# A change to a kernel

A Trainium2 kernel in raw Bass. Each change is traced through the code before it is run; then its result is given, and at the end why.

## The inputs

From the reference program:

~~~python
kernel_name = 'mk_decoder_preln_d1_seqx_r8_259a26'
~~~

The reference program's inputs, by name, type and shape:

~~~text
x: float32 [32, 64, 256]
ctx_2048: float32 [32, 64, 256]
L0_attn_Wq: float32 [256, 256]
L0_attn_Wk: float32 [256, 256]
L0_attn_Wv: float32 [256, 256]
L0_attn_Wo: float32 [256, 256]
L0_xattn_Wq: float32 [256, 256]
L0_xattn_bq: float32 [256]
L0_xattn_Wkv: float32 [256, 512]
L0_xattn_bkv: float32 [512]
L0_xattn_Wp: float32 [256, 256]
L0_xattn_bp: float32 [256]
L0_ffn_gate: float32 [8, 256]
L0_ffn_expert_bias: float32 [8]
L0_ffn_w1: float32 [8, 128, 256]
L0_ffn_w2: float32 [8, 256, 128]
L0_ffn_w3: float32 [8, 128, 256]
L0_ffn_shared_w1: float32 [128, 256]
L0_ffn_shared_w2: float32 [256, 128]
L0_ffn_shared_w3: float32 [128, 256]
~~~

## The kernel

This version passes the check below. Parts that the changes do not touch are left out, as marked.

~~~python
from contextlib import ExitStack
import numpy as np
import concourse.bass as bass
from concourse import mybir
F32 = mybir.dt.float32
BF16 = mybir.dt.bfloat16
F16 = mybir.dt.float16
U16 = mybir.dt.uint16
ALU = mybir.AluOpType
ACT = mybir.ActivationFunctionType
AX = mybir.AxisListType
P = 128
D = 256
C = D // P
# ... lines 15 to 29 left out
LN255 = float(np.log(255.0))
# ... lines 31 to 33 left out
class Tile:
    def __init__(self, idx):
        self.idx, self.par = idx, idx % 2
# ... lines 37 to 40 left out
    def exists(self):
        return 0 <= self.idx < T
    def count(self, n, extra=0):
        return self.idx * n + extra
    def due(self, n, extra=0):
        return self.idx * n + extra if self.idx * n + extra > 0 else None
    def pairs(self, n, extra=0):
        return self.idx // 2 * n + extra
# ... lines 49 to 51 left out
def layer_kernel(nc, a):
    with ExitStack() as ctx:
        def sb(name, shape, dt=F32):
            return ctx.enter_context(nc.sbuf_tensor(name, shape, dt))
        def sem(name):
            return ctx.enter_context(nc.semaphore(name))
        ident = sb("ident", [P, P])
        ident_bf = sb("ident_bf", [P, P], BF16)
        ident_f16 = sb("ident_f16", [P, P], F16)
        rope_cos = sb("rope_cos", [P, HD])
        rope_sin = sb("rope_sin", [P, HD])
        ones_row = sb("ones_row", [1, P])
        minus_half = sb("minus_half", [P, 1])
        earlier = sb("earlier", [P, E, E])
        w_qkv = sb("w_qkv", [P, C, 3 * D])
        w_o = sb("w_o", [P, C, D])
        w_xq = sb("w_xq", [P, C, D])
        b_xq = sb("b_xq", [1, D])
        early = sb("early", [P, 4 * D])
        w_kv = early[:].rearrange("p (c n) -> p c n", c=C)
# ... lines 72 to 78 stand in the diff
        w_s3 = sb("w_s3", [P, C, F])
        w_s2 = sb("w_s2", [F, D])
        w_1 = sb("w_1", [P, E, C, F], BF16)
        w_3 = sb("w_3", [P, E, C, F], BF16)
        w_2 = sb("w_2", [F, E, D], BF16)
        v_max = sb("v_max", [P, C])
        v_scale = sb("v_scale", [P, C])
        v_inv = sb("v_inv", [P, C])
        k_max = sb("k_max", [P, 2 * H])
        k_scale = sb("k_scale", [P, 2 * H])
        k_inv = sb("k_inv", [P, 2 * H])
# ... lines 90 to 110 left out
        x_in = sb("x_in", [P, 2, D])
        x_one = sb("x_one", [P, 2, D])
        x_two = sb("x_two", [P, D])
# ... lines 114 to 134 left out
        ho_t = sb("ho_t", [P, C, P])
# ... lines 136 to 143 left out
        xo_t = sb("xo_t", [P, C, P])
# ... lines 145 to 160 left out
        bank = {n: ctx.enter_context(nc.psum_tensor(f"ps_{n}", [P, 512], F32)) for n in (5, 6, 7)}
        bank_bf = {n: bank[n][:, :].bitcast(BF16) for n in bank}
# ... lines 163 to 165 left out
        w_loaded = sem("w_loaded")
# ... lines 167 to 191 left out
        x_loaded = [sem(f"x_loaded{i}") for i in range(2)]
        ln_stat = [sem(f"ln_stat{i}") for i in range(3)]
        ln_scaled = [sem(f"ln_scaled{i}") for i in range(3)]
        ln_done = [sem(f"ln_done{i}") for i in range(3)]
        ln_turned = [sem(f"ln_turned{i}") for i in range(3)]
        ln_kept = [sem(f"ln_kept{i}") for i in range(3)]
        qkv_made = sem("qkv_made")
        qkv_kept = sem("qkv_kept")
        rope_done = sem("rope_done")
        multiplied = sem("multiplied")
        fold_done = sem("fold_done")
        reduced = sem("reduced")
        hs_shift = sem("hs_shift")
        hs_exped = sem("hs_exped")
        hs_summed = sem("hs_summed")
        ho_done = sem("ho_done")
        ho_turned = sem("ho_turned")
# ... lines 209 to 215 stand in the diff
        q_kept = sem("q_kept")
        rows_cleared = sem("rows_cleared")
        sum_inverted = sem("sum_inverted")
        sum_spread = sem("sum_spread")
        sum_turned = sem("sum_turned")
        xo_kept = sem("xo_kept")
        xo_done = sem("xo_done")
        xo_projected = sem("xo_projected")
        two_done = sem("two_done")
        gate_made = sem("gate_made")
        shared_made = sem("shared_made")
# ... lines 227 to 238 left out
        out_done = sem("out_done")
        stored = sem("stored")
        settled = sem("settled")
# ... lines 242 to 247 left out
        def _(sp):
            def load_x(t):
                if (due := (t + -1).due(1)) is not None:
                    sp.wait_ge(one_done, due)
                    sp.sem_inc(settled, 1)
                sp.dma_start(x_in[:, t.par, :], a["x"][bass.ds(t.idx, 1)].rearrange("o p d -> (o p) d")
                             ).then_inc(x_loaded[t.par], 16)
            load_x(Tile(0))
            for buf, name in ((ident, "ident"), (w_qkv, "w_qkv"), (rope_cos, "rope_cos"), (rope_sin, "rope_sin")):
# ... lines 257 to 261 left out
            for buf, name in ((w_o, "w_o"), (w_xq, "w_xq"), (b_xq, "b_xq"), (w_p, "w_p"),
                              (b_p, "b_p"), (w_gate, "w_gate"), (b_expert, "b_expert"),
                              (earlier, "earlier"), (w_s1, "w_s1"), (w_s3, "w_s3"),
                              (w_s2, "w_s2")):
                sp.dma_start(buf[:], a[name]).then_inc(w_loaded, 16)
# ... lines 267 to 271 left out
            def store(t):
                sp.wait_ge(out_done, t.count(1, 1))
                sp.sem_inc(settled, 1)
                sp.dma_start(a["out"][bass.ds(t.idx, 1)].rearrange("o p d -> (o p) d"), x_out[:]
                             ).then_inc(stored, 16)
            def body(t):
                for h in range(H):
# ... lines 279 to 282 left out
                    if t.exists():
                        sp.wait_ge(prob_ready, t.count(H, h + 1))
                        sp.sem_inc(settled, 1)
                        if (due := t.due(H, h - RING + 1)) is not None:
                            sp.wait_ge(pv_done, due)
                            sp.sem_inc(settled, 1)
# ... lines 289 to 297 left out
        def _(pool):
            pool.memset(ones_row[:], 1.0).then_inc(const_made, 1)
# ... lines 300 to 302 left out
            def ln_scale(kind, t):
                pool.wait_ge(ln_stat[kind], t.count(2, 2))
                pool.sem_inc(settled, 1)
                if (due := t.due(1)) is not None:
                    pool.wait_ge(ln_done[kind], due)
                    pool.sem_inc(settled, 1)
                pool.tensor_scalar(var_eps[:, kind:kind + 1], mean_var[:, kind, 1:2], EPS, None, ALU.add
                    ).then_inc(ln_scaled[kind], 1)
                pool.wait_ge(ln_scaled[kind], t.count(3, 1))
                pool.sem_inc(settled, 1)
                pool.tensor_tensor(rstd[:, kind:kind + 1], var_eps[:, kind:kind + 1], minus_half[:],
                                   ALU.pow).then_inc(ln_scaled[kind], 1)
                pool.wait_ge(ln_scaled[kind], t.count(3, 2))
                pool.sem_inc(settled, 1)
# ... lines 317 to 326 stand in the diff
                pool.tensor_tensor(hs[:], hs[:], over(hs_max[:], H), ALU.subtract).then_inc(hs_shift, 1)
            def norm_ho(t):
                pool.wait_ge(reduced, t.count(8, 8))
                pool.sem_inc(settled, 1)
                pool.wait_ge(hs_summed, t.count(2, 2))
                pool.sem_inc(settled, 1)
                if (due := t.due(1)) is not None:
                    pool.wait_ge(ho_turned, due)
                    pool.sem_inc(settled, 1)
                pool.tensor_tensor(ho_n[:], ho[:], over(hs_inv[:], HD), ALU.mult).then_inc(ho_done, 1)
            def spread_sums(t):
                pool.wait_ge(sum_inverted, t.count(1, 1))
                pool.sem_inc(settled, 1)
                if (due := t.due(1)) is not None:
                    pool.wait_ge(sum_turned, due)
                    pool.sem_inc(settled, 1)
# ... lines 343 to 346 left out
            def choose(t):
                pool.wait_ge(gate_scored, t.count(2, 2))
                pool.sem_inc(settled, 1)
                for i in range(2):
                    if (due := t.due(EG)) is not None:
                        pool.wait_ge(routed_done[i], due)
                        pool.sem_inc(settled, 1)
# ... lines 354 to 356 left out
                pool.tensor_tensor(biased, sig, b_expert[:], ALU.add).then_inc(gate_chain, 1)
                pool.wait_ge(gate_chain, t.count(11, 1))
                pool.sem_inc(settled, 1)
                pool.tensor_tensor(ahead[:], others, mine, ALU.subtract).then_inc(gate_chain, 1)
                pool.wait_ge(gate_chain, t.count(11, 2))
                pool.sem_inc(settled, 1)
# ... lines 363 to 365 left out
                pool.sem_inc(settled, 1)
                pool.tensor_tensor(ties[:], ties[:], earlier[:], ALU.mult).then_inc(gate_chain, 1)
                pool.wait_ge(gate_chain, t.count(11, 5))
                pool.sem_inc(settled, 1)
                pool.tensor_tensor(beats[:], beats[:], ties[:], ALU.add).then_inc(gate_chain, 1)
                pool.wait_ge(gate_chain, t.count(11, 6))
                pool.sem_inc(settled, 1)
                pool.tensor_tensor(ties[:, :, 0:4], beats[:, :, 0:4], beats[:, :, 4:8], ALU.add
                    ).then_inc(gate_chain, 1)
                pool.wait_ge(gate_chain, t.count(11, 7))
                pool.sem_inc(settled, 1)
                pool.tensor_tensor(ties[:, :, 4:6], ties[:, :, 0:2], ties[:, :, 2:4], ALU.add
                    ).then_inc(gate_chain, 1)
                pool.wait_ge(gate_chain, t.count(11, 8))
                pool.sem_inc(settled, 1)
                pool.tensor_tensor(rank, ties[:, :, 4], ties[:, :, 5], ALU.add).then_inc(gate_chain, 1)
                pool.wait_ge(gate_chain, t.count(11, 9))
                pool.sem_inc(settled, 1)
                pool.tensor_scalar(rank, rank, 2.0, None, ALU.is_lt).then_inc(gate_chain, 1)
                pool.wait_ge(gate_chain, t.count(11, 10))
                pool.sem_inc(settled, 1)
                pool.tensor_tensor(routed_gate[:], rank, sig, ALU.mult).then_inc(gate_chain, 1)
            def rope(t):
                pool.wait_ge(qkv_kept, t.count(2, 1))
                pool.sem_inc(settled, 1)
                if (due := t.due(8)) is not None:
                    pool.wait_ge(multiplied, due)
                    pool.sem_inc(settled, 1)
# ... lines 394 to 401 left out
                pool.sem_inc(settled, 1)
                pool.tensor_tensor(qk_rot[:], qk_rot[:], qk_sin[:], ALU.add).then_inc(rope_done, 1)
            def multiply(i, t, a_, b_):
                if (due := t.due(12, FOLDED[i - 2] - (12 if i < 2 else 0))) is not None:
                    pool.wait_ge(fold_done, due)
                    pool.sem_inc(settled, 1)
                pool.tensor_tensor(product[:, i % 2], a_, b_, ALU.mult).then_inc(multiplied, 1)
            def fold(i, t):
                r = i % 2
                pool.wait_ge(multiplied, t.count(8, i + 1))
                pool.sem_inc(settled, 1)
                if (due := t.due(8, i - 1)) is not None:
                    pool.wait_ge(reduced, due)
                    pool.sem_inc(settled, 1)
                pool.tensor_tensor(folded[:, r], product[:, r, :, :, 0:HD // 2], product[:, r, :, :, HD // 2:HD],
                                   ALU.add).then_inc(fold_done, 1)
            def fold_more(i, t):
                r = i % 2
                pool.wait_ge(fold_done, t.count(12, FOLDED[i]))
                pool.sem_inc(settled, 1)
                pool.tensor_tensor(folded[:, r, :, :, 0:HD // 4], folded[:, r, :, :, 0:HD // 4],
                                   folded[:, r, :, :, HD // 4:HD // 2], ALU.add).then_inc(fold_done, 1)
            def score_products(j, t):
                if j == 0:
                    pool.wait_ge(rope_done, t.count(4, 4))
                    pool.sem_inc(settled, 1)
# ... lines 428 to 431 left out
            def value_products(j, t):
                if j == 0:
                    pool.wait_ge(hs_exped, t.count(1, 1))
                    pool.sem_inc(settled, 1)
                    pool.wait_ge(qkv_kept, t.count(2, 2))
                    pool.sem_inc(settled, 1)
# ... lines 438 to 440 left out
            def body(t):
# ... lines 442 to 464 left out
                    fold_more(0, a)
                if n.exists():
                    ln_scale(1, n)
                if a.exists():
                    fold_more(1, a)
                    score_products(2, a)
                    score_products(3, a)
                if m.exists():
                    choose(m)
                if a.exists():
                    fold(2, a)
# ... lines 476 to 483 stand in the diff
                    value_products(1, a)
                    fold(G, a)
                    fold(G + 1, a)
            def all_scores(t):
                for j in range(0, G, 2):
                    score_products(j, t)
                    score_products(j + 1, t)
                    for i in (j, j + 1):
                        fold(i, t)
                    for i in (j, j + 1):
                        fold_more(i, t)
# ... lines 495 to 500 left out
            value_products(0, first)
            value_products(1, first)
            fold(G, first)
            fold(G + 1, first)
            ln_scale(0, second)
            value_products(2, first)
            value_products(3, first)
            fold(G + 2, first)
            fold(G + 3, first)
            norm_ho(first)
            pool.wait_ge(k_chain, 6 * (T // 2))
# ... lines 512 to 519 stand in the diff
            value_products(0, second)
            value_products(1, second)
            fold(G, second)
            fold(G + 1, second)
            over_tiles(body)
        @block.scalar
        def _(act):
            act.wait_ge(qkv_loaded, 16 * 4)
            act.copy(ident_bf[:], ident[:]).then_inc(ident_cast, 1)
            act.copy(ident_f16[:], ident[:]).then_inc(ident_cast, 1)
            def keep_keys(t):
                act.wait_ge(k_turned, t + 1)
                act.copy(keys[:, :, P * t:P * t + P], ps_pv[:, :].bitcast(BF16).rearrange("p (a q) -> p a q", a=H // 2)
                         ).then_inc(keys_ready, 1)
            def high_part_of_keys(u):
# ... lines 535 to 540 left out
                act.copy(k_parts[:, r, :, :, 0, :].rearrange("p a h d -> p (a h) d"), k_deq[:, r]
                         ).then_inc(k_high, 1)
            def middle_part_of_keys(u):
                r = u % 2
                act.wait_ge(k_rested, u + 1)
                act.copy(k_parts[:, r, :, :, 1, :].rearrange("p a h d -> p (a h) d"), k_rest[:, r]
# ... lines 547 to 555 left out
                if u < T // 2:
                    bias_values(u)
                if 2 <= u:
                    keep_keys(2 * (u - 2) + 1)
                if u < T // 2:
                    high_part_of_keys(u)
                if 1 <= u <= T // 2:
                    middle_part_of_keys(u - 1)
            def keep_values(w):
                act.wait_ge(v_turned, w + 1)
                act.copy(values[:, 4 * w:4 * w + 4, :, 0::2, :].rearrange("p a g j d -> p (a g) j d"),
                         ps_score[:, w // 2, w % 2, :].bitcast(F16).rearrange("p (g j d) -> p g j d", j=2, d=HD)
# ... lines 568 to 573 stand in the diff
                               scale=rstd[:, kind:kind + 1]).then_inc(ln_done[kind], 1)
            def ln_keep(kind, t):
                act.wait_ge(ln_turned[kind], t.count(1, 1))
                if (due := t.due((2, 1, 1)[kind])) is not None:
                    act.wait_ge((qkv_made, xq_made, shared_made)[kind], due)
                act.copy(normed_t[:, kind].rearrange("p c q -> p (c q)"), bank[5][:, 0:D]).then_inc(ln_kept[kind], 1)
            def keep_qkv(i, t):
                act.wait_ge(qkv_made, t.count(2, i + 1))
                if i == 0:
                    if (due := t.due(4)) is not None:
                        act.wait_ge(rope_done, due)
                    act.copy(qk[:].rearrange("p h d -> p (h d)"), bank[6][:, :]).then_inc(qkv_kept, 1)
                else:
                    if (due := t.due(8)) is not None:
                        act.wait_ge(multiplied, due)
                    act.copy(v_tok[:].rearrange("p d h -> p h d"), heads(bank[7][:, 0:D])).then_inc(qkv_kept, 1)
# ... lines 590 to 596 left out
            def keep_ho(t):
                act.wait_ge(ho_turned, t.count(1, 1))
                if (due := t.due(1)) is not None:
                    act.wait_ge(ho_projected, due)
                act.copy(ho_t[:].rearrange("p c q -> p (c q)"), bank[5][:, 0:D]).then_inc(ho_kept, 1)
            def keep_queries(t):
# ... lines 603 to 607 left out
                for j in range(2):
                    rows = slice(P // 2 * j, P // 2 * j + P // 2)
                    act.copy(queries[rows, t.par, :, j, :], bank_bf[5][rows, :].rearrange("p (a q) -> p a q", q=P)
                             ).then_inc(q_kept, 1)
            def exp_head(h, t):
# ... lines 613 to 615 left out
                    act.wait_ge(prob_turned[s], due)
                if h == 2 and t.starts():
                    act.wait_ge(k_split, T // 2)
                if h == 0:
                    if (due := (t + -1).due(1)) is not None:
                        act.wait_ge(sum_inverted, due)
                act.activation(prob[:, s, :].bitcast(U16), score[:, s, :], ACT.Exp,
                               bias=exp_bias[:, s:s + 1], scale=-1.0,
                               accum_out=prob_sum[:, t.par, h:h + 1]).then_inc(prob_ready, 1)
            def keep_xo(t):
                act.wait_ge(pv_done, t.count(H, H))
# ... lines 627 to 632 stand in the diff
                    act.wait_ge(gate_scored, due)
                act.activation(gate_exp[:], bank[5][:, 0:E], ACT.Exp, scale=-1.0).then_inc(gate_exped, 1)
            def shared_tanhs(t):
                act.wait_ge(shared_made, t.count(1, 1))
                if (due := t.due(2)) is not None:
                    act.wait_ge(shared_chain, due)
                act.activation(shared_tanh[:], bank[7][:, 0:P], ACT.Tanh, scale=0.5).then_inc(shared_tanhed, 1)
            def route(i, t):
                act.wait_ge(gate_chain, t.count(11, 11))
                act.wait_ge(ln_done[2], t.count(1, 1))
                if (due := t.due(2)) is not None:
# ... lines 644 to 647 left out
            def keep_routed(i, t):
# ... lines 649 to 651 left out
                act.copy(routed_t[:, EG * i:EG * i + EG].rearrange("p e c q -> p (e c q)"), bank_bf[6 + i]
                         ).then_inc(routed_kept, 1)
            def hidden_tanh(i, t):
# ... lines 655 to 657 left out
                act.activation(tanh[:].rearrange("p e q -> p (e q)"), bank[(5, 7)[i]][:, :], ACT.Tanh, scale=0.5
                               ).then_inc(hidden_tanhed, 1)
            def body(t):
                a, n, m, o = t + 2, t + 1, t + -1, t + -2
                late = 2 if t.starts() else 0
                behind = late // 2
                for h in range(H):
# ... lines 665 to 667 left out
                        hidden_tanh(0, m)
                    if t.starts() and h == 2:
                        head_exp(n)
                    if a.exists():
                        if h == 1 + behind:
                            ln_apply(0, x_in[:, a.par, :], a)
                        if h == 2 + behind:
                            ln_keep(0, a)
                        if h == 4 + behind:
                            keep_qkv(0, a)
                        if h == 7:
# ... lines 679 to 686 stand in the diff
                        if h == 9:
                            ln_keep(2, m)
                        if h == 10:
                            gate_exponentials(m)
                    if n.exists():
                        if h == 10 + late:
                            ln_apply(1, x_one[:, n.par, :], n)
                        if h == 11 + late:
                            ln_keep(1, n)
                    if m.exists() and h == 12:
                        shared_tanhs(m)
# ... lines 698 to 701 left out
                    if n.exists() and h == 13 + late:
# ... lines 703 to 710 left out
            ln_apply(0, x_in[:, 0, :], first)
            ln_keep(0, first)
            keep_qkv(0, first)
            keep_qkv(1, first)
            act.wait_ge(kv_loaded, 16 * 3)
            for u in range(T // 2 + 2):
                if u == 4:
                    head_exp(first)
                if u == 7:
                    ln_apply(0, x_in[:, 1, :], second)
                if u == 8:
                    ln_keep(0, second)
                if u == 9:
                    keep_qkv(0, second)
# ... lines 725 to 730 stand in the diff
            keep_values(1)
            keep_values(2)
            keep_queries(first)
            keep_values(3)
            over_tiles(body)
        @block.vector
        def _(dve):
            def quantise_keys(u):
                r = u % 2
                kp = ps_score[:, 0, r, :].rearrange("p (h d) -> p h d", d=HD)
                dve.wait_ge(k_product, u + 1)
# ... lines 742 to 752 left out
                dve.tensor_scalar(k_int[:], k_int[:], MAGIC, MAGIC, ALU.add, ALU.subtract
# ... lines 754 to 785 left out
            def scale_values():
                dve.wait_ge(w_loaded, 16 * 11)
# ... lines 788 to 792 left out
                for c in range(C):
                    dve.tensor_scalar(v_t[:, c, :], v_t[:, c, :], v_inv[:, c:c + 1], MAGIC, ALU.mult, ALU.add
                                      ).then_inc(v_chain, 1)
            def round_values():
# ... lines 797 to 799 left out
                for c in range(C):
                    dve.tensor_scalar(w_p[:, c, :], w_p[:, c, :], v_scale[:, c:c + 1], 1.0 / UNIT, ALU.mult, ALU.mult
# ... lines 802 to 807 left out
            def ln_gather(kind, x, t):
                if (due := t.due(3)) is not None:
                    dve.wait_ge(ln_scaled[kind], due)
                dve.bn_stats(stats[:, kind, :], x).then_inc(ln_stat[kind], 1)
            def ln_combine(kind, t):
                dve.wait_ge(ln_stat[kind], t.count(2, 1))
                dve.sem_inc(settled, 1)
                dve.bn_aggr(mean_var[:, kind, :], stats[:, kind, :]).then_inc(ln_stat[kind], 1)
            def reduce_scores(j, t):
# ... lines 817 to 820 left out
                dve.tensor_reduce(hs[:, G * j:G * j + G, :], folded[:, j % 2, :, :, 0:HD // 4], AX.X, ALU.add).then_inc(reduced, 1)
# ... lines 822 to 824 left out
            def sum_scores(t):
                dve.wait_ge(hs_exped, t.count(1, 1))
                dve.tensor_reduce(hs_sum[:], hs_exp[:], AX.X, ALU.add).then_inc(hs_summed, 1)
            def invert_sums(t):
                dve.wait_ge(hs_summed, t.count(2, 1))
                if (due := t.due(1)) is not None:
                    dve.wait_ge(ho_done, due)
                dve.reciprocal(hs_inv[:], hs_sum[:]).then_inc(hs_summed, 1)
            def reduce_values(j, t):
                dve.wait_ge(fold_done, t.count(12, 2 * G + j + 1))
                if j == 0:
# ... lines 836 to 847 stand in the diff
                                  ).then_inc(q_chain, 1)
            def quantise_queries(t):
                dve.wait_ge(q_chain, t.count(6, 1))
                dve.tensor_scalar(q_scale[:], q_max[:], HD ** -0.5 / 127.0, FLOOR, ALU.mult, ALU.max).then_inc(q_chain, 1)
                dve.wait_ge(q_chain, t.count(6, 2))
                dve.reciprocal(q_inv[:], q_scale[:]).then_inc(q_chain, 1)
                if (due := (t + -1).due(2 * H)) is not None:
                    dve.wait_ge(score_kept, due)
                dve.tensor_scalar(q_neg[:, t.par, :], q_scale[:], -1.0, None, ALU.mult).then_inc(q_chain, 1)
                dve.wait_ge(q_chain, t.count(6, 4))
                dve.scalar_tensor_tensor(out=q_float[:], in0=heads(bank[6][:, 0:D]), scalar=HD ** -0.5,
# ... lines 859 to 862 left out
                dve.tensor_scalar(q_parts[:, :, 0:3, :], q_float[:].unsqueeze(2).to_broadcast([P, H, 3, HD]),
                                  MAGIC, MAGIC, ALU.add, ALU.subtract).then_inc(q_chain, 1)
            def keep_scores(h, t):
                s = h % RING
                for i in range(2):
# ... lines 868 to 876 left out
                    dve.tensor_scalar(score[:, s, HALF * i:HALF * i + HALF], ps_score[:, i].rearrange("p b k -> p (b k)"),
                                      q_neg[:, t.par, h:h + 1], None, ALU.mult, ALU.min,
                                      accum_out=low[:, s, i:i + 1]).then_inc(score_kept, 1)
            def bias(h, t):
# ... lines 881 to 884 left out
                dve.tensor_scalar(exp_bias[:, s:s + 1], low[:, s, 0:1], low[:, s, 1:2], LN255, ALU.min, ALU.add
                                  ).then_inc(bias_ready, 1)
            def cross_sum(t):
                dve.wait_ge(prob_ready, t.count(H, H))
                if (due := t.due(2)) is not None:
                    dve.wait_ge(sum_spread, due)
                dve.reciprocal(sum_inv[:], prob_sum[:, t.par, :]).then_inc(sum_inverted, 1)
            def cross_norm(t):
                dve.wait_ge(sum_turned, t.count(1, 1))
                dve.wait_ge(xo_kept, t.count(1, 1))
                if (due := t.due(1)) is not None:
# ... lines 896 to 909 stand in the diff
                    dve.wait_ge(gate_chain, due)
                dve.tensor_scalar(gate[:, 0, :], gate_exp[:], 1.0, None, ALU.add
                    ).then_inc(gate_scored, 1)
                dve.wait_ge(gate_scored, t.count(2, 1))
                dve.reciprocal(gate[:, 1, :], gate[:, 0, :]).then_inc(gate_scored, 1)
            def route_last(t):
                dve.wait_ge(gate_chain, t.count(11, 11))
                dve.wait_ge(ln_done[2], t.count(1, 1))
                if (due := t.due(2)) is not None:
                    dve.wait_ge(routed_turned, due)
                for e in range(EG, E):
                    dve.tensor_scalar(routed[:, e, :], normed[:, 2, :], routed_gate[:, e:e + 1], None, ALU.mult
                                      ).then_inc(routed_done[1], 1)
            def silu_mul(t, chain, n, at, out, th, first_, second):
                dve.scalar_tensor_tensor(out=th, in0=th, scalar=1.0, in1=first_, op0=ALU.add, op1=ALU.mult
# ... lines 925 to 928 left out
            def shared_hidden(t):
# ... lines 930 to 932 left out
                silu_mul(t, shared_chain, 2, 0, shared_h[:], shared_tanh[:], bank[7][:, 0:P],
                         bank[7][:, P:2 * P])
            def expert_hidden(i, t):
# ... lines 936 to 942 left out
                silu_mul(t, hidden_chain, 4, 2 * i, flat(expert_h[:, EG * i:EG * i + EG]), flat(tanh[:]),
                         bank[(5, 7)[i]][:, :], bank[(6, 5)[i]][:, :])
            def add_out(t):
# ... lines 946 to 948 left out
                dve.tensor_tensor(x_out[:], x_two[:], bank[6][:, 0:D], ALU.add).then_inc(out_done, 1)
            def loaded(t):
                dve.wait_ge(x_loaded[t.par], t.pairs(16, 16))
            def body(t):
                a, n, m, o = t + 2, t + 1, t + -1, t + -2
                late = 2 if t.starts() else 0
                for h in range(H):
                    if t.exists():
                        keep_scores(h, t)
                    if a.exists():
                        if h == 0:
                            loaded(a)
                            ln_gather(0, x_in[:, a.par, :], a)
                        if h in (10, 11):
                            reduce_scores(h - 10, a)
                        if h == 14:
                            reduce_scores(2, a)
                            reduce_scores(3, a)
# ... lines 967 to 974 stand in the diff
                        if h in (1, 2) and not t.starts():
# ... lines 976 to 983 stand in the diff
                        if h == 0:
                            reduce_scores(1, n)
                            cast_experts(2)
                        if h == 1:
                            reduce_scores(2, n)
                            reduce_scores(3, n)
                            largest_score(n)
                        if h == 3:
                            sum_scores(n)
                            invert_sums(n)
                        if 5 <= h < 9:
                            reduce_values(h - 5, n)
                    if a.exists() and h == 0:
                        ln_combine(0, a)
                    if o.exists():
                        if h < 2:
                            expert_hidden(h, o)
                        if h == 2:
                            add_out(o)
                    if m.exists():
# ... lines 1004 to 1011 stand in the diff
                            invert_sums(n)
# ... lines 1013 to 1020 stand in the diff
                        if h == 10:
                            gate_scores(m)
                        if h == 13:
                            shared_hidden(m)
                            if not t.exists():
                                route_last(m)
                    if n.exists() and h == 12 + late:
                        largest_query(n)
                        quantise_queries(n)
                    if a.exists():
                        if h == 14:
# ... lines 1032 to 1034 left out
            ln_gather(0, x_in[:, 0, :], first)
# ... lines 1036 to 1039 left out
            for u in range(T // 2 + 2):
# ... lines 1041 to 1049 left out
                if u == 4:
                    sum_scores(first)
                    invert_sums(first)
                if u == 5:
                    value_maxima(0)
                    loaded(second)
                    ln_gather(0, x_in[:, 1, :], second)
                    ln_combine(0, second)
                if 5 <= u < 9:
                    reduce_values(u - 5, first)
                if u == 6:
                    cast_experts(0)
# ... lines 1062 to 1070 stand in the diff
            largest_query(first)
            quantise_queries(first)
            reduce_scores(0, second)
            over_tiles(body)
        @block.tensor
        def _(pe):
            def product_chunks(out, lhs, rhs, start=True, stop=True):
                for c in range(C):
                    mm = pe.matmul(out, lhs[c], rhs[c], start=start and c == 0, stop=stop and c == C - 1)
                return mm
            def turn_two(out, src):
                for c in range(C):
                    mm = pe.transpose(out[:, P * c:P * c + P], src[:, P * c:P * c + P], ident[:])
                return mm
            pe.wait_ge(qkv_loaded, 16 * 4)
            def key_product(u):
                if 6 * (u - 1) - 2 > 0:
                    pe.wait_ge(k_chain, 6 * (u - 1) - 2)
                for i in range(2):
                    t = 2 * u + i
                    o = ps_score[:, 0, u % 2, D * i:D * i + D]
                    product_chunks(o, [cond_t[:, c, P * t:P * t + P] for c in range(C)],
                                   [w_kv[:, c, 0:D] for c in range(C)], stop=False)
                    mm = pe.matmul(o, ones_row[:], b_k[:], start=False, stop=True)
                mm.then_inc(k_product, 1)
            def value_product(u):
# ... lines 1097 to 1099 left out
                product_chunks(ps_score[:, 1, u % 2, :],
# ... lines 1101 to 1132 left out
            def ln_turn(kind, t):
                pe.wait_ge(ln_done[kind], t.count(1, 1))
                if kind == 1:
                    if (due := (t + -1).due(1)) is not None:
                        pe.wait_ge(gate_exped, due)
                turn_two(bank[5], normed[:, kind, :]).then_inc(ln_turned[kind], 1)
            def queries_or_keys(i, t):
                if (due := (t + -3).due(1)) is not None:
                    pe.wait_ge(out_done, due)
# ... lines 1142 to 1144 left out
                mm = product_chunks(bank[6][:, D * i:D * i + D], [normed_t[:, 0, c, :] for c in range(C)],
                                    [w_qkv[:, c, D * i:D * i + D] for c in range(C)])
                if i == 1:
                    mm.then_inc(qkv_made, 1)
            def own_values(c, t):
                mm = pe.matmul(bank[7][:, 0:D], normed_t[:, 0, c, :], w_qkv[:, c, 2 * D:3 * D], start=c == 0,
                               stop=c == C - 1)
                if c == C - 1:
                    mm.then_inc(qkv_made, 1)
            def ho_turn(t):
                pe.wait_ge(ho_done, t.count(1, 1))
                turn_two(bank[5], ho_n[:].rearrange("p h d -> p (h d)")).then_inc(ho_turned, 1)
            def ho_project(t):
# ... lines 1158 to 1165 stand in the diff
                    pe.wait_ge(two_done, due)
                product_chunks(bank[6][:, 0:D], [normed_t[:, 1, c, :] for c in range(C)],
                               [w_xq[:, c, :] for c in range(C)], stop=False)
                pe.matmul(bank[6][:, 0:D], ones_row[:], b_xq[:], start=False, stop=True).then_inc(xq_made, 1)
            def q_turn(t):
                pe.wait_ge(q_chain, t.count(6, 6))
                for j in range(H // 2):
                    mm = pe.transpose(bank_bf[5][:, P * j:P * j + P],
                                      q_parts[:, 2 * j:2 * j + 2].rearrange("p h a d -> p (h a d)"), ident_bf[:])
                mm.then_inc(q_turned, 1)
            def scores(h, i, t):
# ... lines 1177 to 1180 left out
                for b in range(2):
                    k0 = HALF * i + KEYS * b
                    mm = pe.matmul(ps_score[:, i, b, :], queries[:, t.par, h // 2, h % 2, :],
# ... lines 1184 to 1197 left out
                                       start=(i == 0 and first), stop=(i == T - 1 and last))
                        if i == T - 1:
                            mm.then_inc(pv_done, 1)
            def sum_turn(t):
                pe.wait_ge(sum_spread, t.count(2, 2))
                for c in range(C):
                    mm = pe.transpose(bank[5][:, P * c:P * c + P], sum_wide[:, P * c:P * c + P], ident[:])
                mm.then_inc(sum_turned, 1)
            def xo_project(t):
                pe.wait_ge(xo_done, t.count(1, 1))
                if (t + 3).exists():
# ... lines 1209 to 1216 stand in the diff
                    pe.wait_ge(ln_kept[2], t.count(1, 1))
                    product_chunks(bank[5][:, 0:E], xt, [w_gate[:, c, :] for c in range(C)]).then_inc(gate_made, 1)
                    if (t + 2).exists():
                        pe.wait_ge(one_done, (t + 2).count(1, 1))
                    product_chunks(bank[7][:, 0:P], [w_s1[:, c, :] for c in range(C)], xt)
                else:
                    product_chunks(bank[7][:, P:2 * P], [w_s3[:, c, :] for c in range(C)], xt).then_inc(shared_made, 1)
            def routed_turn(i, t):
                if (due := t.due(EG, EG)) is not None:
                    pe.wait_ge(routed_done[i], due)
                pe.wait_ge(two_done, t.count(1, 1))
# ... lines 1228 to 1235 left out
            def experts(i, j, t):
# ... lines 1237 to 1246 left out
                for e in range(EG):
                    mm = product_chunks(bank[b][:, P * e:P * e + P], [w[:, EG * i + e, c, :] for c in range(C)],
                                        [routed_t[:, EG * i + e, c, :] for c in range(C)])
                mm.then_inc(hidden_made, 1)
            def experts_out(t):
                pe.wait_ge(hidden_chain, t.count(4, 4))
                out = bank[6][:, 0:D]
# ... lines 1254 to 1257 left out
            def body(t):
                a, n, m, o = t + 2, t + 1, t + -1, t + -2
                late = 2 if t.starts() else 0
                behind = late // 2
                for h in range(H):
# ... lines 1263 to 1296 left out
                    if n.exists():
                        if h == 7 + late:
                            ho_turn(n)
                        if h == 8 + late:
# ... lines 1301 to 1306 left out
                    if n.exists():
                        if h == 11 + late:
                            ln_turn(1, n)
                        if h == 12 + late:
                            xq(n)
                        if h == 13 + late:
# ... lines 1313 to 1327 left out
            for u in range(T // 2 + 2):
# ... lines 1329 to 1333 left out
                if u == 8:
# ... lines 1335 to 1339 left out
                    pe.wait_ge(w_loaded, 16 * 11)
# ... lines 1341 to 1348 left out
def kernel(x, ctx_2048, L0_attn_Wq, L0_attn_Wk, L0_attn_Wv, L0_attn_Wo, L0_xattn_Wq, L0_xattn_bq,
           L0_xattn_Wkv, L0_xattn_bkv, L0_xattn_Wp, L0_xattn_bp, L0_ffn_gate, L0_ffn_expert_bias,
# ... lines 1351 to 1353 left out
    def chunked(w):
        return np.asarray(w).reshape(C, P, -1).transpose(1, 0, 2)
    def experts_in(w):
        return np.asarray(w).reshape(E, F, C, P).transpose(3, 0, 2, 1).reshape(P, E, C * F)
    turned = np.arange(D).reshape(C, 2, G, HD).transpose(0, 2, 1, 3).reshape(D)
    w_kv = np.asarray(L0_xattn_Wkv)
    b_kv = np.asarray(L0_xattn_bkv)
    pos = (np.arange(P) % SEQ).astype(np.float32)
    inv = (1.0 / np.float32(10000.0) ** (np.arange(0, HD, 2, dtype=np.float32) / HD)).astype(np.float32)
    ang = pos[:, None] * inv[None, :]
    cos = np.repeat(np.cos(ang), 2, axis=1).astype(np.float32)
    sin = np.stack([-np.sin(ang), np.sin(ang)], axis=2).reshape(P, HD).astype(np.float32)
    arrays = {
        "x": np.asarray(x).reshape(T, P, D),
        "cond_t": np.asarray(ctx_2048).reshape(T // 4, KEYS, C, P).transpose(0, 3, 2, 1),
        "w_qkv": chunked(np.concatenate([np.asarray(w).T for w in (L0_attn_Wq, L0_attn_Wk, L0_attn_Wv)], axis=1)),
        "w_o": chunked(np.asarray(L0_attn_Wo).T),
        "w_xq": chunked(L0_xattn_Wq),
        "b_xq": np.asarray(L0_xattn_bq).reshape(1, D),
        "w_kv": chunked(np.concatenate([w_kv[:, :D], w_kv[:, D:][:, turned]], axis=1)),
# ... lines 1374 to 1380 stand in the diff
        "w_3": experts_in(L0_ffn_w3),
        "w_2": np.asarray(L0_ffn_w2).transpose(2, 0, 1),
        "w_s1": chunked(np.asarray(L0_ffn_shared_w1).T),
        "w_s3": chunked(np.asarray(L0_ffn_shared_w3).T),
        "w_s2": np.asarray(L0_ffn_shared_w2).T,
        "rope_cos": cos,
        "rope_sin": sin,
        "ident": np.eye(P, dtype=np.float32),
        "earlier": np.broadcast_to(np.tril(np.ones((E, E), np.float32), -1), (P, E, E)),
    }
    arrays = {n: np.ascontiguousarray(v) for n, v in arrays.items()}
    nc = bacc.Bacc("TRN2", target_bir_lowering=False, num_devices=1)
    aps = {n: nc.dram_tensor(f"in_{n}", v.shape, F32, kind="ExternalInput").ap() for n, v in arrays.items()}
    aps["out"] = nc.dram_tensor("out_0", (T, P, D), F32, kind="ExternalOutput").ap()
    layer_kernel(nc, aps)
    r = run_bass_kernel_spmd(nc, [{f"in_{n}": v for n, v in arrays.items()}], core_ids=[0])
    return r.results[0]["out_0"].reshape(32, SEQ, D)
~~~

## The check

Each version is built for the chip and then run in the instruction-level simulator with its race detector on. The run must end, and the outputs must be finite and agree with the reference within bounds. A version can fail by a data race, a semaphore race, a deadlock, NaN or inf, wrong values, a read of memory that it has not written, or a refusal by the build. The simulator fills memory that was never written with NaN and refuses most reads of bytes that still belong to an earlier tile.

## Change 1, to the kernel above

~~~diff
--- before.py
+++ after.py
@@ -72,7 +72,7 @@
         b_k = sb("b_k", [1, D])
         b_v = sb("b_v", [P, C])
         w_p = sb("w_p", [P, C, D])
-        b_p = sb("b_p", [P, D])
+        b_p = sb("b_p", [1, D])
         w_gate = sb("w_gate", [P, C, E])
         b_expert = sb("b_expert", [P, E])
         w_s1 = sb("w_s1", [P, C, F])
@@ -209,7 +209,6 @@
         ho_kept = sem("ho_kept")
         ho_projected = sem("ho_projected")
         one_done = sem("one_done")
-        bias_added = sem("bias_added")
         xq_made = sem("xq_made")
         q_chain = sem("q_chain")
         q_turned = sem("q_turned")
@@ -317,10 +316,6 @@
                 pool.tensor_scalar(shift[:, kind:kind + 1], mean_var[:, kind, 0:1],
                                    rstd[:, kind:kind + 1], -1.0, ALU.mult, ALU.mult
                     ).then_inc(ln_scaled[kind], 1)
-            def add_bias(t):
-                pool.wait_ge(ln_done[1], t.count(1, 1))
-                pool.sem_inc(settled, 1)
-                pool.tensor_tensor(x_one[:, t.par, :], x_one[:, t.par, :], b_p[:], ALU.add).then_inc(bias_added, 1)
             def shift_scores(t):
                 pool.wait_ge(hs_shift, t.count(2, 1))
                 pool.sem_inc(settled, 1)
@@ -476,8 +471,6 @@
                     fold(3, a)
                     fold_more(2, a)
                     fold_more(3, a)
-                if n.exists():
-                    add_bias(n)
                 if a.exists():
                     shift_scores(a)
                     value_products(0, a)
@@ -512,8 +505,6 @@
             pool.memset(queries[:].rearrange("p r a j q -> p (r a j q)").bitcast(F32), 0.0).then_inc(rows_cleared, 1)
             rope(second)
             ln_scale(1, first)
-            pool.wait_ge(w_loaded, 16 * 11)
-            add_bias(first)
             all_scores(second)
             shift_scores(second)
             ln_scale(0, Tile(2))
@@ -568,6 +559,8 @@
                          ).then_inc(values_ready, 1)
             def ln_apply(kind, x, t):
                 act.wait_ge(ln_scaled[kind], t.count(3, 3))
+                if kind > 0:
+                    act.wait_ge((one_done, two_done)[kind - 1], t.count(1, 1))
                 if (due := t.due(1)) is not None:
                     act.wait_ge(ln_turned[kind], due)
                 act.activation(normed[:, kind, :], x, ACT.Identity, bias=shift[:, kind:kind + 1],
@@ -627,6 +620,16 @@
                 if (due := t.due(1)) is not None:
                     act.wait_ge(xo_done, due)
                 act.copy(xo_raw[:].rearrange("p c q -> p (c q)"), ps_pv[:, 0:D]).then_inc(xo_kept, 1)
+            def keep_one(t):
+                act.wait_ge(ln_stat[1], t.count(2, 1))
+                if (due := (t + -1).due(1)) is not None:
+                    act.wait_ge(xo_projected, due)
+                act.copy(x_one[:, t.par, :], bank[7][:, 0:D]).then_inc(one_done, 1)
+            def keep_two(t):
+                act.wait_ge(ln_stat[2], t.count(2, 1))
+                if (due := t.due(1)) is not None:
+                    act.wait_ge(out_done, due)
+                act.copy(x_two[:], bank[6][:, 0:D]).then_inc(two_done, 1)
             def gate_exponentials(t):
                 act.wait_ge(gate_made, t.count(1, 1))
                 if (due := t.due(2)) is not None:
@@ -679,8 +682,12 @@
                             keep_qkv(1, a)
                     if m.exists() and h == 2:
                         keep_xo(m)
+                    if m.exists() and h == 6:
+                        keep_two(m)
                     if n.exists() and h == 7 + late:
                         keep_ho(n)
+                    if n.exists() and h == 8 + late:
+                        keep_one(n)
                     if m.exists():
                         if h == 8:
                             ln_apply(2, x_two[:], m)
@@ -725,6 +732,7 @@
                     keep_ho(first)
                     keep_qkv(1, second)
                 keys_and_values(u)
+            keep_one(first)
             ln_apply(1, x_one[:, 0, :], first)
             ln_keep(1, first)
             keep_values(0)
@@ -836,12 +844,6 @@
                     if (due := t.due(1)) is not None:
                         dve.wait_ge(ho_done, due)
                 dve.tensor_reduce(ho[:, G * j:G * j + G, :], folded[:, j % 2], AX.X, ALU.add).then_inc(reduced, 1)
-            def add_one(t):
-                dve.wait_ge(ho_projected, t.count(1, 1))
-                dve.wait_ge(x_loaded[t.par], t.pairs(16, 16))
-                if (due := (t + -1).due(1)) is not None:
-                    dve.wait_ge(two_done, due)
-                dve.tensor_tensor(x_one[:, t.par, :], x_in[:, t.par, :], bank[7][:, 0:D], ALU.add).then_inc(one_done, 1)
             def largest_query(t):
                 dve.wait_ge(xq_made, t.count(1, 1))
                 dve.tensor_reduce(q_max[:], heads(bank[6][:, 0:D]), AX.X, ALU.max, apply_absolute_value=True
@@ -896,14 +898,6 @@
                     dve.wait_ge(xo_projected, due)
                 dve.tensor_tensor(xo_t[:].rearrange("p c q -> p (c q)"), bank[5][:, 0:D],
                                   xo_raw[:].rearrange("p c q -> p (c q)"), ALU.mult).then_inc(xo_done, 1)
-            def add_two(t):
-                dve.wait_ge(xo_projected, t.count(1, 1))
-                dve.wait_ge(bias_added, t.count(1, 1))
-                if (due := t.due(1)) is not None:
-                    dve.wait_ge(out_done, due)
-                if (due := t.due(1)) is not None:
-                    dve.wait_ge(ln_done[2], due)
-                dve.tensor_tensor(x_two[:], x_one[:, t.par, :], bank[6][:, 0:D], ALU.add).then_inc(two_done, 1)
             def gate_scores(t):
                 dve.wait_ge(gate_exped, t.count(1, 1))
                 if (due := t.due(11)) is not None:
@@ -967,8 +961,6 @@
                     if m.exists():
                         if h == (3 if t.exists() else 1):
                             cross_sum(m)
-                        if h == 6:
-                            add_two(m)
                     if n.exists():
                         if h == 0 and not t.starts():
                             sum_scores(n)
@@ -976,8 +968,6 @@
                             reduce_values(h - 1, n)
                         if h == 4 and not t.starts():
                             reduce_values(3, n)
-                        if h == 8 + late:
-                            add_one(n)
                     if t.exists():
                         bias(h, t)
                     if t.starts():
@@ -1004,8 +994,8 @@
                         if h == 5:
                             cross_norm(m)
                         if h == 6:
-                            dve.wait_ge(two_done, m.count(1, 1))
-                            ln_gather(2, x_two[:], m)
+                            dve.wait_ge(xo_projected, m.count(1, 1))
+                            ln_gather(2, bank[6][:, 0:D], m)
                             ln_combine(2, m)
                     if n.exists() and not t.starts():
                         if h == 0:
@@ -1013,8 +1003,8 @@
                         if h == 3:
                             reduce_values(2, n)
                     if n.exists() and h == 8 + late:
-                        dve.wait_ge(one_done, n.count(1, 1))
-                        ln_gather(1, x_one[:, n.par, :], n)
+                        dve.wait_ge(ho_projected, n.count(1, 1))
+                        ln_gather(1, bank[7][:, 0:D], n)
                     if n.exists() and h == 8 + late:
                         ln_combine(1, n)
                     if m.exists():
@@ -1062,9 +1052,8 @@
                 if u == 8:
                     value_maxima(1)
             scale_values()
-            add_one(first)
-            dve.wait_ge(one_done, 1)
-            ln_gather(1, x_one[:, 0, :], first)
+            dve.wait_ge(ho_projected, 1)
+            ln_gather(1, bank[7][:, 0:D], first)
             ln_combine(1, first)
             round_values()
             cast_experts(1)
@@ -1158,8 +1147,10 @@
                 pe.wait_ge(ho_kept, t.count(1, 1))
                 if (t + 1).exists():
                     pe.wait_ge(qkv_kept, (t + 1).count(2, 2))
-                product_chunks(bank[7][:, 0:D], [ho_t[:, c, :] for c in range(C)], [w_o[:, c, :] for c in range(C)]
-                               ).then_inc(ho_projected, 1)
+                pe.wait_ge(x_loaded[t.par], t.pairs(16, 16))
+                product_chunks(bank[7][:, 0:D], [ho_t[:, c, :] for c in range(C)], [w_o[:, c, :] for c in range(C)],
+                               stop=False)
+                pe.matmul(bank[7][:, 0:D], ident[:], x_in[:, t.par, :], start=False, stop=True).then_inc(ho_projected, 1)
             def xq(t):
                 pe.wait_ge(ln_kept[1], t.count(1, 1))
                 if (due := (t + -1).due(1)) is not None:
@@ -1209,8 +1200,11 @@
                     pe.wait_ge(qkv_kept, (t + 3).count(2, 1))
                 if (due := t.due(1)) is not None:
                     pe.wait_ge(out_done, due)
-                product_chunks(bank[6][:, 0:D], [xo_t[:, c, :] for c in range(C)], [w_p[:, c, :] for c in range(C)]
-                               ).then_inc(xo_projected, 1)
+                pe.wait_ge(one_done, t.count(1, 1))
+                out = bank[6][:, 0:D]
+                product_chunks(out, [xo_t[:, c, :] for c in range(C)], [w_p[:, c, :] for c in range(C)], stop=False)
+                pe.matmul(out, ident[:], x_one[:, t.par, :], start=False, stop=False)
+                pe.matmul(out, ones_row[:], b_p[:], start=False, stop=True).then_inc(xo_projected, 1)
             def gate_and_shared(i, t):
                 xt = [normed_t[:, 2, c, :] for c in range(C)]
                 if i == 0:
@@ -1374,7 +1368,7 @@
         "b_k": b_kv[:D].reshape(1, D),
         "b_v": b_kv[D:][turned].reshape(C, P).T,
         "w_p": chunked(np.asarray(L0_xattn_Wp)[turned]),
-        "b_p": np.broadcast_to(np.asarray(L0_xattn_bp).reshape(1, D), (P, D)),
+        "b_p": np.asarray(L0_xattn_bp).reshape(1, D),
         "w_gate": chunked(np.asarray(L0_ffn_gate).T),
         "b_expert": np.broadcast_to(np.asarray(L0_ffn_expert_bias).reshape(1, E), (P, E)),
         "w_1": experts_in(L0_ffn_w1),
~~~

### Trace

1. The diff, in order.
- `b_p` shrinks from [P, D] to [1, D], on the device and in the host array.
- `bias_added` and the Pool function `add_bias` go, with both calls and Pool's `w_loaded` wait of 16*11.
- `ln_apply` gains a wait on `one_done` or `two_done` for kinds 1 and 2.
- ScalarE gains `keep_one` (bank 7 to `x_one`) and `keep_two` (bank 6 to `x_two`), called at h 8+late, at h 6 and once before the loop.
- VectorE loses `add_one` and `add_two`. `ln_gather` of kinds 1 and 2 reads banks 7 and 6 behind `ho_projected` and `xo_projected`.
- TensorE adds an identity product of `x_in` to bank 7, and products of `x_one` and `b_p` to bank 6.

2. Is the arithmetic kept? `pe.matmul(bank[7][:, 0:D], ident[:], x_in[:, t.par, :], start=False, stop=True)` computes ident.T @ x_in, which is x_in, so bank 7 holds the old x_one. In bank 6, w_p chunks, ident @ `x_one` and `ones_row`.T @ `b_p` sum to x_one + bias + projection. The old code added the bias to `x_one` only after `ln_done[1]`, so the kind-1 norm never saw it, and it still does not. `add_two` added bank 6 unscaled, so no scale is missing. Shapes: K=128 with 256 columns; K=1, [1,128] against [1,256]. Each output is 1 KiB, inside one 2 KiB bank. In each group the first chunk alone has `start`, and the last product alone has `stop` and the increment. Value is preserved up to fp32 order.

3. Are the new TensorE operands written before use? `ident` is covered by `pe.wait_ge(qkv_loaded, 16 * 4)`. `b_p` is among the 11 loads of `w_loaded`, and TensorE has `pe.wait_ge(w_loaded, 16 * 11)` in the prologue, ahead of any cross projection. `ones_row` already feeds `key_product` and `xq`. For `x_in`, tile 0 waits `x_loaded[0]` ≥ 16, tile 1 `x_loaded[1]` ≥ 16, tile 2 `x_loaded[0]` ≥ 32. Can tile 2's load fill tile 0's count? `load_x(2)` first waits `one_done` ≥ 1, which follows tile 0's product. Closed, and the same line stops the load overwriting what TensorE reads.

4. Is bank 7 read by two engines at once? VectorE waits `ho_projected` ≥ t+1 and runs `bn_stats`, whose completion makes `ln_stat[1]` 2t+1. `keep_one` waits `ln_stat[1], t.count(2, 1)`: 1, 3, 5 for tiles 0, 1, 2. The second increment comes from `ln_combine`, which waits for the first, so 2t+1 cannot be met by another event of that tile. The Trainium skill's PSUM page says that ScalarE and VectorE reading one bank and quadrant together collide, even read against read; this wait separates them. `one_done` now follows both readers, so the old waits on it, such as the shared product's `one_done, (t + 2).count(1, 1)`, still cover bank 7.

5. Bank 6 likewise: `xo_projected`, then `bn_stats`, then `keep_two` behind `ln_stat[2]` ≥ 2t+1, then `two_done`. `xq` of the next tile waits `two_done`, and `routed_turn` waits `two_done, t.count(1, 1)` before the experts of that tile. Both VectorE and ScalarE are finished by then.

6. Can `keep_one` overwrite `x_one` while it is read? The slot was last used by tile t-2. `(t + -1).due(1)` on `xo_projected` gives nothing for t=0 and 1, and 1 for t=2, meaning tile 0's projection is complete. For a last tile T-1 it is T-2, again tile T-3's projection. That projection also comes after the older `ln_apply(1)` through the kept chain. In the other direction `xo_project` waits `one_done` ≥ t+1, and `ln_apply` waits `one_done` before reading what its own engine wrote.

7. `x_two` has one slot. Readers are `ln_apply(2)` and `add_out`. `keep_two(t)` waits `out_done` ≥ t, after the previous `add_out`. The dropped `ln_done[2]` wait: the previous `ln_apply(2)` precedes the experts and hence `out_done`, so order holds without it. Does `add_out` see the new ScalarE write? Its own waits are partly left out, but it consumes expert output from TensorE, which passed `two_done` in `routed_turn`. Ordered.

8. What did Pool's removed `w_loaded` wait protect? `choose` reads `b_expert` and `earlier`. It waits `gate_scored`, which VectorE raises in `gate_scores`, and VectorE passed `dve.wait_ge(w_loaded, 16 * 11)` in `scale_values`. The order is carried. `bias_added` has no printed wait left.

9. Can ScalarE's earlier blocking form a cycle? At h 6, `keep_two(m)` needs VectorE's gather, which needs `xo_project(m)`. That needs `xo_done` from VectorE at h 5, `out_done` of count m (for m > 0) from VectorE's `add_out` at h 2, `one_done(m)` from an earlier body or the prologue, and `qkv_kept(a)` of count 2a+1, made by ScalarE at h 4 (+behind). All come before. The old `add_two` stood ahead of `bias(6, t)`, so the passing TensorE order could not need head 6's exponential before the projection. The new gather stands after that bias, which loosens it.
At h 8+late, `keep_one(n)` needs `ho_project(n)`, which needs `keep_qkv(1, a)` at h 7 and `keep_ho(n)` at h 7+late, both earlier on ScalarE. Its `xo_projected` bound concerns m, awaited already at h 6. At late=2 there is no m.

10. Prologue: VectorE gathers after `scale_values`, where `add_one` stood. ScalarE reaches `keep_one(first)` after its loop, where `ln_apply(1)` already waited on that result. `ho_project(first)` needs `qkv_kept` ≥ 4, given by `keep_qkv(1, second)` inside the loop. No cycle is visible.

11. Engine rules: `bn_stats` has one PSUM input of 256 fp32; ScalarE reads fp32 PSUM and writes SBUF. Neither breaks a rule on the PSUM page.

12. Forecast: a pass. The riskiest new access is ScalarE's copy of a bank that VectorE has just gathered, closed by `act.wait_ge(ln_stat[1], t.count(2, 1))` and its kind-2 twin. Residual risk lies in the left-out TensorE placement and in ScalarE's new stop at h 6.

Verdict before the run: it passes the check (chance of passing: 88 in 100).

### Result

The version passed the check. It also gave the right result on a Trainium2 chip.

## Why change 1 passed

A near version failed with a data race:

~~~text
RaceCondition: Single-core race (core 0)
READ(x_one) without proper synchronization with prior op WRITE(x_one) which is Activation instruction #53, but this READ is only synchronized with Activation instructions through #51.
Prior Instruction I-4365 : ACT TensorCopy wait:S[ln_stat1]>=1 out=[dt.float32@x_one_set:[[512, 128], [1, 256]]] in=[dt.float32@ps_7_set:[[512, 128], [1, 256]]]  update:S[one_done]++1
[cut]
~~~

From that version to this one:

~~~diff
--- before.py
+++ after.py
@@ -560,4 +560,6 @@
             def ln_apply(kind, x, t):
                 act.wait_ge(ln_scaled[kind], t.count(3, 3))
+                if kind > 0:
+                    act.wait_ge((one_done, two_done)[kind - 1], t.count(1, 1))
                 if (due := t.due(1)) is not None:
                     act.wait_ge(ln_turned[kind], due)
~~~

The weakest place is `ln_apply`, which now reads what its own engine has just written. `keep_one` copies bank 7 to `x_one` on ScalarE and raises `one_done`; in the prologue `ln_apply(1, x_one[:, 0, :], first)` follows directly. `ln_scaled[1]` >= 3 proves only that VectorE's statistics and Pool's scaling are done. VectorE raises `ln_stat[1]` and Pool's scaling waits on it; the copy also waits on it but does not raise it.

`act.wait_ge((one_done, two_done)[kind - 1], t.count(1, 1))` closes this. For tile 0 it asks `one_done` >= 1, which only the completed copy gives. For kind 2, `two_done` does the same for `keep_two` and `x_two`.

The near version differs by those two lines alone. Its message names the write: the copy from `ps_7_set`, waiting `S[ln_stat1]>=1` and updating `one_done`, Activation #53. The reader is synchronised only through #51. The message is cut before naming that reader, but the two lines that remove the fault stand in `ln_apply`, and the other printed reader of `x_one`, `xo_project`, waits `one_done` itself, so the reader is `ln_apply`.

The rule comes from the message: a place later in the same queue does not order a read after a write. The Bass rule that same-engine waits are often required agrees.

In the kernel before the change, VectorE's `add_one` wrote `x_one`, and `ln_gather` waited `one_done`, so `ln_stat` and `ln_scaled` carried that write to ScalarE.

The trace in hindsight. Step 6 decided it: "`ln_apply` waits `one_done` before reading what its own engine wrote". Step 12 instead ranked the copy of the bank as riskiest.

Step 5 is false in "`xq` of the next tile waits `two_done`". The wait uses `(t + -1).due(1)`, so `xq` of tile 2 asks `two_done` >= 1, tile 0's copy: the tile two later waits, not the next.

Steps 9 and 12 rested partly on left-out TensorE placement. The pass settles that neither the new stop at h 6 nor the one at h 8+late deadlocks in this run, and that the bank 6 and bank 7 handovers raise no race there. The right result on the chip is one run's evidence.

To carry over. When a buffer's producer moves onto the engine that also reads it, check that a wait or an explicit drain ahead of the reader still covers the producing instruction, since a chain through other engines that formerly passed through the write may no longer include it.
